# A change to a kernel

A Trainium2 kernel in raw Bass for eight cores. Each change is traced through the code before it is run; then its result is given, and at the end why.

## The inputs

From the reference program:

~~~python
kernel_name = 'mk_vit_tower_d1_tok_img768_r4_cf57db'
~~~

The reference program's inputs, by name, type and shape, before any split over the cores:

~~~text
x: float32 [32, 96, 96, 3]
L0_tok_W: float32 [768, 192]
L0_tok_b: float32 [192]
L0_tok_emb_table: float32 [38, 192]
L0_attn_w_qkv: float32 [576, 192]
L0_attn_w_proj: float32 [192, 192]
L0_attn_b_proj: float32 [192]
L0_ffn_ln1_g: float32 [192]
L0_ffn_ln1_b: float32 [192]
L0_ffn_in_proj_w: float32 [576, 192]
L0_ffn_in_proj_b: float32 [576]
L0_ffn_out_proj_w: float32 [192, 192]
L0_ffn_out_proj_b: float32 [192]
L0_ffn_ln2_g: float32 [192]
L0_ffn_ln2_b: float32 [192]
L0_ffn_router_w: float32 [8, 192]
L0_ffn_router_b: float32 [8]
L0_ffn_w1: float32 [8, 192, 768]
L0_ffn_b1: float32 [8, 768]
L0_ffn_w2: float32 [8, 768, 192]
L0_ffn_b2: float32 [8, 192]
~~~

## The kernel

This version passes the check below. Parts that the changes do not touch are left out, as marked.

~~~python
from contextlib import ExitStack
import numpy as np
import concourse.bass as bass
from concourse import mybir
F32 = mybir.dt.float32
ALU = mybir.AluOpType
ACT = mybir.ActivationFunctionType
AX = mybir.AxisListType
CORES, IMAGES, GRID, PATCH, D = 8, 32, 6, 16, 192
OWN = IMAGES // CORES
OTHERS = IMAGES - OWN
NPATCH = GRID * GRID
TOK = NPATCH + 1
S = TOK + 1
PADS = 64 - TOK
PD = PATCH * PATCH * 3
PC = PD // 128
KB = D // 2
OT = 2
PER = OWN // OT
OR = PER * S
XT = 8
XR = OTHERS * NPATCH // XT
TILES = OT + XT
TILE_ROWS = [OR] * OT + [XR] * XT
OWN_COLS = OWN * S
COLS = OWN_COLS + OTHERS * NPATCH
H, DH = 12, 16
HU = 3
NU = H // HU
NG = NU // 2
R = HU * S
UW = 64
UNITS = IMAGES * NU
ITERS = 6
NP = H // 2
HP = 64 + S
ALPHA = float(min(np.roots([1.0, 7.0, 15.0, 13.0]).real))
BETA = 7.0 + ALPHA
SHIFT = 13.0 / ALPHA / BETA
STEP = 0.25 * ALPHA * BETA
GROUPS = 4
E, DFF = 8, 768
FC = DFF // 128
EU = E * FC
RING = 12
H_BANKS = 6
FIRST_BLOCK = 4
BLOCKS = [range(0, FIRST_BLOCK)] + [range(j, min(j + H_BANKS, EU)) for j in range(FIRST_BLOCK, EU, H_BANKS)]
KC = D // 64
SPREAD = 3
WARM_UP = 7
FILL = {(0, 9): 8, (0, 11): 10}
LATE = [(1, 11), (1, 12)]
EPS = 1e-5
SCALE = DH ** -0.5
ROOT = float(np.float32(np.sqrt(PADS)))
BIG = 3.0e38
CHUNK_TILES = 2
CHUNK_IMAGES = CHUNK_TILES * XR // NPATCH
CHUNKS = [(0, OWN, 0, OT)] + [(OWN + i * CHUNK_IMAGES, CHUNK_IMAGES, OT + i * CHUNK_TILES, CHUNK_TILES)
                              for i in range(XT // CHUNK_TILES)]
HALVES = 2
KEY_IMAGES = OWN + 2 * CHUNK_IMAGES
def key_image(img):
    return img if img < OWN else OWN + (img - OWN) % (2 * CHUNK_IMAGES)
HALF_ROWS = [slice(0, 64), slice(64, 128)]
BATCHES = [(0, OWN, g, 0) for g in range(NG)]
for chunk in range(1, len(CHUNKS)):
    first = CHUNKS[chunk][0]
    for i, n in ((0, OWN), (OWN, CHUNK_IMAGES - OWN)):
        BATCHES += [(first + i, n, g, chunk) for g in range(NG)]
def last_batch(chunk):
    return max(b for b, batch in enumerate(BATCHES) if batch[3] == chunk)
BATCH_UNITS = [n * HALVES for _, n, _, _ in BATCHES]
UNIT0 = [sum(BATCH_UNITS[:b]) for b in range(len(BATCHES))]
OWN_UNITS = OWN * NU
SUM_ROWS = HU * len(BATCHES)
SUM_COLS = max(BATCH_UNITS) * S
FIRST_SUM, LAST_SUM = 0, len(BATCHES) - 1
C_ID = 0
C_SHIFT = C_ID + 128
C_W = C_SHIFT + S
C_HEAD = C_W + 1
C_ONE = C_HEAD + HU
C_HALF = C_ONE + 128
C_STACK = C_HALF + 1
C_SEL = C_STACK + 64
C_COLS = C_SEL + 2 * SUM_ROWS - HU
def build(nc, pat_own, pat_oth, w_tok, pos, b_tok, consts, wqk1, wv1, wproj1, bproj1, wqk2, bq2, bk2, wv2, bv2,
          wproj2, bproj2, affine, affine2, router, b_router, w1, w2, b1, b2, pick, out):
    with ExitStack() as ctx:
        embedding = ExitStack()
        scoring = ExitStack()
        def sb(name, shape, stack=ctx):
            return stack.enter_context(nc.sbuf_tensor(f"{name}_sb", shape, F32))
        def sem(name):
            return ctx.enter_context(nc.semaphore(name))
        def sems(name, n):
            return [sem(f"{name}{i}") for i in range(n)]
        pt_own = sb("pt_own", [128, OT, PC, OR], embedding)
        pt_oth = sb("pt_oth", [128, XT, PC, XR], embedding)
        wtok = sb("wtok", [128, PC, D], embedding)
        posb = sb("posb", [128, 3, D], embedding)
        btok = sb("btok", [128, 3, D], embedding)
        embedding_end = nc.sbuf_base
        embedding.close()
        X = [sb(f"x_{s}", [128, NP, S]) for s in range(OWN)]
        V = [sb(f"v_{s}", [128, NP, S]) for s in range(OWN)]
        W = [sb(f"w_{s}", [128, NP, S]) for s in range(OWN)]
        gall = [sb(f"gall_{s}", [128, NP, S]) for s in range(OWN)]
        at = sb("at", [S, OWN, H, S])
        ht = sb("ht", [128, RING, OWN_COLS])
        cb = sb("cb", [128, E, OWN_COLS])
        if nc.sbuf_base < embedding_end:
            sb("embedding_rest", [128, (embedding_end - nc.sbuf_base) // 4])
        qm = sb("qm", [128, NG, IMAGES, HU, S], scoring)
        kt = sb("kt", [128, NG, KEY_IMAGES, HALVES, S], scoring)
        xt = sb("xt", [KB, 2, COLS], scoring)
        ex = sb("ex", [R, UNITS, S], scoring)
        scoring_end = nc.sbuf_base
        scoring.close()
        w2t = sb("w2t", [128, E, FC * D])
        nt = sb("nt", [KB, OT, NG, OR])
        h2 = sb("h2", [OR, OT, D])
        u = sb("u", [OR, OT, D])
        ub = sb("ub", [OR, OT, D])
        xp = sb("xp", [OR, OT, D])
        xd = sb("xd", [OR, OT, KC, 2, 64])
        hacc = sb("hacc", [OR, OT, D])
        stat2 = sb("stat2", [OR, OT, 6])
        mv2 = sb("mv2", [OR, OT, 2])
        ve2 = sb("ve2", [OR, OT])
        rs2 = sb("rs2", [OR, OT])
        xn2 = sb("xn2", [OR, OT, D])
        x2 = [sb("x2a", [KB, OWN_COLS]), sb("x2b", [KB, OWN_COLS])]
        qm2 = sb("qm2", [128, NG, OWN, HU, S])
        v2 = sb("v2", [S, OWN, NU * UW])
        ot = sb("ot", [128, OT, NG, OR])
        xm = sb("xm", [128, KC, OWN_COLS])
        lg = sb("lg", [OR, OT, 2 * E])
        top8 = sb("top8", [OR, OT, 8])
        top2 = sb("top2", [OR, OT, 8])
        lrep = sb("lrep", [OR, OT, 2 * E])
        chosen = sb("chosen", [OR, OT, E])
        pe8 = sb("pe8", [OR, OT, E])
        psel = sb("psel", [OR, OT, E])
        psum1 = sb("psum1", [OR, OT])
        pinv1 = sb("pinv1", [OR, OT])
        cmb = sb("cmb", [OR, OT, E])
        yt = sb("yt", [128, KC, OWN_COLS])
        outs = sb("outs", [OR, OT, D])
        ex2 = sb("ex2", [R, OT, 2 * GROUPS, TOK])
        mx2, zs2, rz2 = [sb(n, [R, OT, 2 * GROUPS]) for n in ("mx2", "zs2", "rz2")]
        if nc.sbuf_base < scoring_end:
            sb("scoring_rest", [128, (scoring_end - nc.sbuf_base) // 4])
        assert nc.sbuf_base >= scoring_end
        kt2 = sb("kt2", [128, NG, OWN, HALVES, S])
        cst = sb("cst", [128, C_COLS])
        ident = cst[:, C_ID:C_ID + 128]
        shift_eye = cst[0:HP, C_SHIFT:C_SHIFT + S]
        wcol = cst[0:R, C_W:C_W + 1]
        sel = [cst[0:R, C_SEL + SUM_ROWS - (b + 1) * HU:C_SEL + 2 * SUM_ROWS - (b + 1) * HU] for b in range(len(BATCHES))]
        head = [cst[:, C_HEAD + h:C_HEAD + h + 1] for h in range(HU)]
        minus_half = cst[:, C_HALF:C_HALF + 1]
        stack = cst[:, C_STACK:C_STACK + 64]
        ones = cst[:, C_ONE:C_ONE + R]
        w1t = sb("w1t", [128, E, FC // 2, KC, 128])
        cmbt = sb("cmbt", [128, OWN_COLS])
        wqk = [[sb(f"wqk{l}{k}", [KB, 2 * NG, 128]) for k in range(2)] for l in range(2)]
        wv = [[sb(f"wv{l}{k}", [KB, (D, NU * UW)[l]]) for k in range(2)] for l in range(2)]
        wproj = [sb(f"wproj{l}", [(KB, 128)[l], NG, D]) for l in range(2)]
        bproj = [sb(f"bproj{l}", [OR, D]) for l in range(2)]
        bq = sb("bq", [128, NG, HU])
        bk = sb("bk", [128, NG])
        bv = sb("bv", [S, NU * UW])
        aff = sb("aff", [KB, 4])
        aff2 = sb("aff2", [128, 2 * KC])
        wr = sb("wr", [64, KC, E])
        br = sb("br", [OR, E])
        b1t = sb("b1t", [128, E, FC])
        b2t = sb("b2t", [128, D])
        pickt = sb("pickt", [128, E, 128])
        hown = sb("hown", [OR, OT, D])
        hx = sb("hx", [XR, 2, D])
        xn = sb("xn", [128, 2, D])
        stats = sb("stats", [128, 2, 6])
        mv = sb("mv", [128, 2, 2])
        veps = sb("veps", [128, 2])
        rstd = sb("rstd", [128, 2])
        mx = sb("mx", [R, UNITS])
        zs = sb("zs", [R, UNITS])
        zr = sb("zr", [R, UNITS])
        rz = sb("rz", [R, UNITS])
        rowsum = sb("rowsum", [R, UNITS])
        an = sb("an", [R, OWN, NU, S])
        vs = sb("vs", [S, OWN, D])
        ubd = sb("ubd", [128, OWN, NP, 2 * DH])
        red = sb("red", [R, 2])
        diag, fin = sb("diag", [R, 2, R]), sb("fin", [R, 3])
        cinv = sb("cinv", [R, 1])
        idle = sb("idle", [128, 256])
        ps = ctx.enter_context(nc.psum_tensor("ps", [128, 8, 512], F32))
        bank = [ps[:, i, :] for i in range(8)]
        emb_bank, qk_bank, tr_bank, sc_bank, cs_bank = bank[0:2], bank[2:4], bank[4], bank[5:7], bank[7]
        at_bank = tr_bank, emb_bank[1]
        U_ORDER = [OWN - 1, *range(OWN - 1)]
        u_bank = [qk_bank[0], qk_bank[1], sc_bank[1], cs_bank]
        inv_bank = [bank[0], bank[1], bank[4], bank[5]]
        chain_bank = [bank[0:4], bank[4:8]]
        pair_bank = [ps[:, 2:4, :], ps[:, 6:8, :]]
        spread_bank = [bank[5], bank[6], bank[2]]
        h_bank, y_bank, out_bank = [bank[0], bank[1], bank[3], bank[4], bank[2], bank[5]], bank[7], [bank[4], bank[0]]
        tok_in, consts_in, pos_in = sems("tok_in", 2), sem("consts_in"), sem("pos_in")
        patches_in = sems("patches_in", OT + XT)
        qk1_in, attn1_in, attn2_in, moe_in, w1_in, w2_in = (sem("qk1_in"), sem("attn1_in"), sem("attn2_in"), sem("moe_in"),
                                                           sem("w1_in"), sem("w2_in"))
        out_done = sem("out_done")
        idle_ready = sem("idle_ready")
        pos_ready, zeroed, zeroed2, cls_done = sem("pos_ready"), sem("zeroed"), sem("zeroed2"), sem("cls_done")
        dve_step = sem("dve_step")
        var2_done, veps2_done, rstd2_done = sems("var2_done", OT), sems("veps2_done", OT), sems("rstd2_done", OT)
        var_done, veps_done, rstd_done = sem("var_done"), sem("veps_done"), sem("rstd_done")
        emb_ps, h_done, xn_done, xt_ps, xt_sb = sem("emb_ps"), sem("h_done"), sem("xn_done"), sem("xt_ps"), sem("xt_sb")
        qk_ps, qk_sb = sem("qk_ps"), sem("qk_sb")
        sc_ps, sub_done, exp_done, rz_done, en_done, cs_ps = (sem("sc_ps"), sem("sub_done"), sem("exp_done"), sem("rz_done"),
                                                              sem("en_done"), sem("cs_ps"))
        an_done, at_ps, at_sb, gram_ps, gram_sb = sem("an_done"), sem("at_ps"), sem("at_sb"), sem("gram_ps"), sem("gram_sb")
        v_ps, v_sb, u_ps, u_sb = sem("v_ps"), sem("v_sb"), sem("u_ps"), sem("u_sb")
        diag_done, spread_ps, cinv_done = sem("diag_done"), sem("spread_ps"), sem("cinv_done")
        x_done, half_ps, r_done, vw_done = (sems("x_done", OWN), sems("half_ps", OWN), sems("r_done", OWN),
                                            sems("vw_done", OWN))
        zeroed3 = sem("zeroed3")
        nt_ps, nt_sb, proj_ps = sem("nt_ps"), sem("nt_sb"), sem("proj_ps")
        hown_b, h2_done, u_done, ub_done, xn2_done = sem("hown_b"), sem("h2_done"), sem("u_done"), sem("ub_done"), sem("xn2_done")
        x2_ps, x2_sb, qk2_ps, qk2_sb0, qk2_sb1 = sem("x2_ps"), sem("x2_sb"), sem("qk2_ps"), sem("qk2_sb0"), sem("qk2_sb1")
        v2_ps, v2_sb = sems("v2_ps", OT), sem("v2_sb")
        sc2_ps, sub2_done, exp2_done, an2_done = sem("sc2_ps"), sem("sub2_done"), sem("exp2_done"), sem("an2_done")
        at2_ps, at2_sb, ot_ps, ot_sb, mix_ps = (sem("at2_ps"), sem("at2_sb"), sem("ot_ps"),
                                                          sem("ot_sb"), sem("mix_ps"))
        xp_done, xm_n, xm_ps, xm_sb, router_ps, lsh_done, pe8_done = (sem("xp_done"), sem("xm_n"), sem("xm_ps"), sem("xm_sb"),
                                                                      sem("router_ps"), sem("lsh_done"), sem("pe8_done"))
        cmb_done, cmbt_ps, cmbt_sb, cb_ps, cb_sb0, cb_sb1 = (sem("cmb_done"), sem("cmbt_ps"), sem("cmbt_sb"), sem("cb_ps"),
                                                             sem("cb_sb0"), sem("cb_sb1"))
        h_ps, gelu_done, hc_done, down_done, yt_sb, yo_ps, outs_done = (
            sem("h_ps"), sem("gelu_done"), sem("hc_done"), sem("down_done"), sem("yt_sb"), sem("yo_ps"),
            sem("outs_done"))
        hacc_done = sem("hacc_done")
        cmbt_zero = sem("cmbt_zero")
        block = ctx.enter_context(nc.Block())
        GROUP_PIECES = HALVES + HU
        QK_PIECES = NG * GROUP_PIECES
        class Steps:
            def __init__(self, eng, sem_):
                self.eng, self.sem, self.n = eng, sem_, 0
            def done(self, ins):
                self.n += 1
                ins.then_inc(self.sem, 1)
            def wait(self):
                self.eng.wait_ge(self.sem, self.n)
        def cols(i):
            return slice(i * OR, (i + 1) * OR) if i < OT else slice(OWN_COLS + (i - OT) * XR, OWN_COLS + (i - OT + 1) * XR)
        def wide(ap, n):
            return ap.unsqueeze(2).to_broadcast([ap.shape[0], ap.shape[1], n])
        def pairs(b):
            return b[0:HP, 0:NP * S].rearrange("p (a n) -> p a n", n=S)
        def images_of(t):
            return range(t * PER, (t + 1) * PER)
        def unit_view(b, n, w=S):
            return b[0:R, 0:n * w].rearrange("p (a n) -> p a n", n=w)
        PE_ORDER = ("E0 E1 E2 T0 E3 T1 Q0 T2 E4 T3 S0 Q1 E5 M0 M1 S1 T4 E6 S2 T5 M2 M3 Q2 E7 M4 M5 S3 T6 E8 S4 T7 M6 M7 "
                    "Q3 E9 S5 T8 M8 M9 S6 T9 M10 M11 Q4 A0 M12 A1 M13 S7 A2 A3 V0 S8 V1 G0 G1 M14 M15 M16 M17 G2 G3").split()
        DVE_ORDER = ("F0 F1 B0 F2 B1 F3 B2 B3 F4 S0 S1 B4 N0 N1 F5 S2 S3 B5 N2 N3 F6 S4 S5 B6 N4 N5 F7 S6 S7 B7 N6 N7 F8 S8 S9 "
                     "B8 N8 N9 F9 S10 S11 B9 N10 N11 S12 S13 A0 N12 N13 S14 S15 N14 N15 S16 S17 N16 N17 G0 G1").split()
        ACT_ORDER = ("T0 T1 Q0 T2 T3 X0 X1 Q1 T4 X2 X3 T5 X4 X5 Q2 T6 X6 X7 T7 X8 X9 Q3 T8 X10 X11 T9 X12 X13 Q4 A0 A1 X14 X15 "
                     "A2 A3 V0 X16 X17 V1").split()
        POOL_ORDER = "R0 R1 R2 R3 R4 C0 N0 N1 R5 N2 N3 R6 N4 N5 R7 N6 N7 R8 N8 N9 R9 N10 N11 N12 N13 N14 N15 N16 N17".split()
        LAG = 1
        SEQUENCE = []
# ... lines 280 to 284 left out
        def spread_copy(copy, i):
            n = min(SPREAD, E - i * SPREAD)
            return copy(cb[:, i * SPREAD:i * SPREAD + n, :],
                        spread_bank[i][:, 0:n * OWN_COLS].rearrange("p (e n) -> p e n", e=n))
        def run_sequence(inverse, chain):
            for kind, t, k in SEQUENCE:
                if kind == "I":
                    inverse(t, k)
                else:
                    chain(t, k)
        def run_experts(units, down, chain):
            for n, block_units in enumerate(BLOCKS):
                units(block_units)
                if n == 0:
                    chain(1, 11)
                    chain(1, 12)
                elif down:
                    down(BLOCKS[n - 1])
            if down:
                down(BLOCKS[-1])
        def run(order, steps):
            for step in order:
                steps[step[0]](int(step[1:]))
# ... lines 308 to 347 left out
        def _(pe):
            mm = nc.tensor.matmul
            def tr(dst, src, n):
                return nc.tensor.transpose(dst, src, ident[0:n, 0:n])
            def keep_busy(free_bank, n):
                for _ in range(n):
                    mm(free_bank[:, 0:128], idle[:, 0:128], idle[:, 0:128], start=True, stop=True)
            pe.wait_ge(idle_ready, 1)
            for b in (0, 1, 4, 5):
                mm(bank[b][:, 0:256], idle[:, 0:128], idle[:, :], start=True, stop=True)
            def embed(i):
                if i > 0:
                    pe.wait_ge(patches_in[i], 16)
                if i >= 2:
                    pe.wait_ge(h_done, i - 1)
                m = TILE_ROWS[i]
                for k in range(PC):
                    if i == 0 and k % (PC // 2) == 0:
                        pe.wait_ge(tok_in[k // (PC // 2)], 32)
                    src = pt_own[:, i, k, :] if i < OT else pt_oth[:, i - OT, k, :]
                    last = mm(emb_bank[i % 2][0:m, 0:D], src, wtok[:, k, :], start=(k == 0), stop=(k == PC - 1))
                last.then_inc(emb_ps, 1)
            def turn(i):
                if i == 0:
                    pe.wait_ge(consts_in, 16)
                pe.wait_ge(xn_done, i + 1)
                if i >= 1:
                    pe.wait_ge(xt_sb, i)
                m = TILE_ROWS[i]
                tr(tr_bank[0:KB, 0:m], xn[0:m, i % 2, 0:KB], m)
                tr(tr_bank[0:KB, 128:128 + m], xn[0:m, i % 2, KB:D], m).then_inc(xt_ps, 1)
# ... lines 379 to 404 left out
                        last = mm(sc_bank[g][0:R, c:c + HALVES * S], qm[:, g, img + i, :, :].rearrange("p h n -> p (h n)"),
                                  kt[:, g, key_image(img + i), :, :].rearrange("p k n -> p (k n)"), start=True, stop=True)
                    last.then_inc(sc_ps, 1)
            def sums(b):
                pe.wait_ge(en_done, b + 1)
                n = BATCH_UNITS[b]
                mm(cs_bank[0:SUM_ROWS, 0:n * S], sel[b], ex[:, UNIT0[b]:UNIT0[b] + n, :].rearrange("p u n -> p (u n)"),
                   start=(b == FIRST_SUM), stop=(b == LAST_SUM)).then_inc(cs_ps, 1)
            def own_at(s):
                pe.wait_ge(an_done, 2)
                if s == 0:
                    pe.wait_ge(xt_sb, TILES)
                    pe.wait_ge(h_done, TILES)
                elif s >= 2:
                    pe.wait_ge(at_sb, s - 1)
                for t in range(NU):
                    last = tr(at_bank[s % 2][0:S, t * R:(t + 1) * R], an[:, s, t, :], R)
                last.then_inc(at_ps, 1)
            def own_v(half):
                if half == 0:
                    pe.wait_ge(attn1_in, ATTN1_IN)
                    pe.wait_ge(qk_sb, QK_PIECES * len(CHUNKS))
                for i in range(PER):
                    s = half * PER + i
                    dst = qk_bank[half][0:S, i * D:(i + 1) * D]
                    tok = slice(s * S, (s + 1) * S)
                    mm(dst, xt[:, 0, tok], wv[0][0][:, :], start=True, stop=False)
                    last = mm(dst, xt[:, 1, tok], wv[0][1][:, :], start=False, stop=True)
                last.then_inc(v_ps, 1)
            def own_gram(s):
                pe.wait_ge(at_sb, s + 1)
                if s == 1:
                    pe.wait_ge(at_sb, OWN)
                if s >= 2:
                    pe.wait_ge(gram_sb, s - 1)
                for h in range(H):
                    p, rows = h // 2, slice(h % 2 * 64, h % 2 * 64 + S)
                    last = mm(emb_bank[s % 2][rows, p * S:(p + 1) * S], at[:, s, h, :], at[:, s, h, :], start=True, stop=True)
                last.then_inc(gram_ps, 1)
            def own_u(i):
                s = U_ORDER[i]
                if i == 0:
                    pe.wait_ge(v_sb, OT)
                for h in range(H):
                    p, rows = h // 2, slice(h % 2 * 64, h % 2 * 64 + S)
                    last = mm(u_bank[i][rows, p * DH:(p + 1) * DH], at[:, s, h, :], vs[:, s, h * DH:(h + 1) * DH],
                              start=True, stop=True)
                last.then_inc(u_ps, 1)
            run(PE_ORDER, {"E": embed, "T": turn, "Q": qk, "S": scores, "M": sums, "A": own_at, "G": own_gram, "V": own_v})
            pe.wait_ge(diag_done, 2)
            mm(sc_bank[0][0:R, 0:2 * R], ones[0:R, :], diag[:, :, :].rearrange("p a n -> p (a n)"), start=True, stop=True)\
                .then_inc(spread_ps, 1)
            for i in range(2):
                own_u(i)
            def half_step(s, k):
                n = k // 2
                if k % 2 == 0:
                    pe.wait_ge(x_done[s], n + 1)
                    left, right = X[s], X[s]
                else:
                    pe.wait_ge(vw_done[s], 2 * (n + 1))
                    left, right = V[s], W[s]
                for h in range(H):
                    p, rows = h // 2, slice(h % 2 * 64, h % 2 * 64 + S)
                    last = mm(inv_bank[s][rows, p * S:(p + 1) * S], left[rows, p, :], right[rows, p, :], start=True, stop=True)
                last.then_inc(half_ps[s], 1)
            def project(src, l, t, dst):
                for g in range(NG):
                    last = mm(dst, src[:, t, g, :], wproj[l][:, g, :], start=(g == 0), stop=(g == NG - 1))
                return last
            def features(t, dst):
                tr(dst[0:KB, 0:OR], xn2[:, t, 0:KB], OR)
                return tr(dst[0:KB, OR:2 * OR], xn2[:, t, KB:D], OR)
            def values2(t, i):
                tok = slice((t * PER + i) * S, (t * PER + i + 1) * S)
                dst = chain_bank[t][1][0:S, i * 256:(i + 1) * 256]
                mm(dst, x2[0][:, tok], wv[1][0][:, :], start=True, stop=False)
                mm(dst, x2[1][:, tok], wv[1][1][:, :], start=False, stop=True).then_inc(v2_ps[t], 1)
            def chain(t, k):
                C = chain_bank[t]
                tok = slice(t * OR, (t + 1) * OR)
                images = range(t * PER, (t + 1) * PER)
                if k == 0:
                    pe.wait_ge(u_sb, 2 * OWN)
                    for s in images:
                        pe.wait_ge(x_done[s], ITERS + 1)
                    for s in images:
                        for p in range(NP):
                            g, j = p // 3, p % 3
                            c = g * OR + s % PER * S
                            last = mm(C[0][j * 32:(j + 1) * 32, c:c + S], ubd[0:HP, s, p, :], X[s][0:HP, p, :], start=True, stop=True)
                    last.then_inc(nt_ps, 1)
                if k == 1:
                    pe.wait_ge(nt_sb, t + 1)
                    project(nt, 0, t, C[1][0:OR, 0:D]).then_inc(proj_ps, 1)
                if k == 3:
                    pe.wait_ge(xn2_done, t + 1)
                    features(t, C[0]).then_inc(x2_ps, 1)
                if k == 4:
                    pe.wait_ge(x2_sb, 2 * (t + 1))
                    if t == 0:
                        pe.wait_ge(attn2_in, ATTN2_IN)
                    for g in range(NG):
                        for kind in range(2):
                            dst = C[2 + g][:, kind * OR:(kind + 1) * OR]
                            mm(dst, wqk[1][0][:, 2 * g + kind, :], x2[0][:, tok], start=True, stop=False)
                            last = mm(dst, wqk[1][1][:, 2 * g + kind, :], x2[1][:, tok], start=False, stop=True)
                        last.then_inc(qk2_ps, 1)
                    values2(t, 0)
                if k == 5:
                    for g, ready in enumerate((qk2_sb0, qk2_sb1)):
                        pe.wait_ge(ready, (HALVES + HU) * (t + 1))
                        if g == t == 0:
                            pe.wait_ge(zeroed2, 1)
                        for s in images:
                            c = s % PER * HALVES * S
                            last = mm(C[2 + g][0:R, c:c + HALVES * S], qm2[:, g, s, :, :].rearrange("p h n -> p (h n)"),
                                      kt2[:, g, s, :, :].rearrange("p k n -> p (k n)"), start=True, stop=True)
                    last.then_inc(sc2_ps, 1)
                    values2(t, 1)
                if k == 6:
                    pe.wait_ge(v2_sb, t + 1)
                    for s in images:
                        pe.wait_ge(an2_done, s + 1)
                        for i in range(NU):
                            last = tr(C[s % PER][0:TOK, i * R:(i + 1) * R], an[:, s, i, 0:TOK], R)
                        last.then_inc(at2_ps, 1)
                if k == 7:
                    pe.wait_ge(at2_sb, PER * (t + 1))
                    for g in range(NG):
                        for s in images:
                            for half in range(2):
                                i = 2 * g + half
                                c = (g * PER + s % PER) * R
                                last = mm(C[2][half * 64:half * 64 + 64, c:c + R],
                                          v2[0:TOK, s, i * UW:(i + 1) * UW],
                                          at[0:TOK, s, i * HU:(i + 1) * HU, :].rearrange("p h n -> p (h n)"), start=True, stop=True)
                    last.then_inc(ot_ps, 1)
                if k == 8:
                    pe.wait_ge(ot_sb, HU * (t + 1))
                    project(ot, 1, t, C[0][0:OR, 0:D]).then_inc(mix_ps, 1)
                if k == 9:
                    pe.wait_ge(xm_n, t + 1)
                    for c in range(KC):
                        last = tr(C[1][:, c * OR:(c + 1) * OR], xd[:, t, c, :, :].rearrange("p i n -> p (i n)"), OR)
                    last.then_inc(xm_ps, 1)
                if k == 10:
                    pe.wait_ge(xm_sb, KC * (t + 1))
                    if t == 0:
                        pe.wait_ge(moe_in, MOE_IN)
                    for c in range(KC):
                        last = mm(C[2][0:OR, 0:E], xm[0:64, c, tok], wr[:, c, :], start=(c == 0), stop=(c == KC - 1))
                    last.then_inc(router_ps, 1)
                if k == 11:
                    pe.wait_ge(cmb_done, t + 1)
                    tr(C[2][0:E, 0:OR], cmb[:, t, :], OR).then_inc(cmbt_ps, 1)
                if k == 12:
                    pe.wait_ge(cmbt_sb, OT)
                    for e in range(E):
                        i = e % SPREAD * OWN_COLS
                        last = mm(spread_bank[e // SPREAD][:, i:i + OWN_COLS], pickt[:, e, :], cmbt[:, :], start=True, stop=True)
                        if e % SPREAD == SPREAD - 1 or e == E - 1:
                            last.then_inc(cb_ps, 1)
            def hidden(units):
                for j in range(units.start, units.stop, 2):
                    e, f = j // FC, j % FC
                    if j == 0:
                        pe.wait_ge(w1_in, 16 * E)
                    if j == FIRST_BLOCK:
                        pe.wait_ge(cmbt_sb, OT)
                        pe.wait_ge(cb_sb0, 2)
                    if j >= H_BANKS:
                        pe.wait_ge(gelu_done, j + 2 - H_BANKS)
                    for c in range(KC):
                        for i, rows in enumerate(HALF_ROWS):
                            last = mm(h_bank[(j + i) % H_BANKS][:, 0:OWN_COLS], w1t[rows, e, f // 2, c, :], xm[rows, c, :],
                                      start=(c == 0), stop=(c == KC - 1))
                            if c == KC - 1:
                                last.then_inc(h_ps, 1)
            def down(units):
                if units.start == 0:
                    pe.wait_ge(w2_in, 16 * E)
                    for c in range(KC):
                        mm(y_bank[0:64, c * OWN_COLS:(c + 1) * OWN_COLS], b2t[:, c * 64:(c + 1) * 64], cmbt[:, :],
                           start=(c == 0), stop=False)
                for j in range(units.start, units.stop, 2):
                    pe.wait_ge(hc_done, j + 2)
                    for c in range(KC):
                        for i, rows in enumerate(HALF_ROWS):
                            e, f = (j + i) // FC, (j + i) % FC
                            last = mm(y_bank[rows, c * OWN_COLS:(c + 1) * OWN_COLS], w2t[:, e, f * D + c * 64:f * D + (c + 1) * 64],
                                      ht[:, (j + i) % RING, :], start=(j == 0 and i == 1 and c == 0), stop=(j + 2 == EU and c == KC - 1))
                            if c == KC - 1:
                                last.then_inc(down_done, 1)
            def inverse(t, k):
                for s in images_of(t):
                    half_step(s, k)
                if t == 0 and k < 2:
                    own_u(2 + k)
            def busy_chain(t, k):
                keep_busy(bank[3], FILL.get((t, k), 0))
                chain(t, k)
            run_sequence(inverse, busy_chain)
            run_experts(hidden, down, busy_chain)
            for t in range(OT):
                pe.wait_ge(yt_sb, t + 1)
                tok = slice(t * OR, (t + 1) * OR)
                for c in range(KC):
                    last = mm(out_bank[t][0:OR, c * 64:(c + 1) * 64], yt[:, c, tok], stack, start=True, stop=True)
                last.then_inc(yo_ps, 1)
        @block.scalar
        def _(act):
            def copy(dst, src, scale=1.0):
                return nc.scalar.activation(dst, src, ACT.Copy, scale=scale)
            def turned(i):
                act.wait_ge(xt_ps, i + 1)
                m = TILE_ROWS[i]
                copy(xt[:, :, cols(i)], tr_bank[0:KB, 0:256].rearrange("p (k n) -> p k n", k=2)[:, :, 0:m]).then_inc(xt_sb, 1)
            def qk(chunk):
                first, n, _, _ = CHUNKS[chunk]
                toks = (0, S) if chunk == 0 else (1, TOK)
                width = n * (toks[1] - toks[0])
                if chunk == 0:
                    act.wait_ge(consts_in, 16)
                    act.wait_ge(zeroed, 2)
                if chunk >= 3:
                    act.wait_ge(sc_ps, last_batch(chunk - 2) + 1)
                for g in range(NG):
                    act.wait_ge(qk_ps, chunk * NG + g + 1)
                    keys, queries = [qk_bank[g][:, i * width:(i + 1) * width].rearrange("p (b n) -> p b n", b=n) for i in range(2)]
                    for half, rows in enumerate(HALF_ROWS):
                        place = key_image(first)
                        copy(kt[rows, g, place:place + n, half, toks[0]:toks[1]], keys[rows]).then_inc(qk_sb, 1)
                    for h in range(HU):
                        copy(qm[:, g, first:first + n, h, toks[0]:toks[1]], queries, head[h]).then_inc(qk_sb, 1)
            def exp(b):
                act.wait_ge(sub_done, b + 1)
                part = ex[:, UNIT0[b]:UNIT0[b] + BATCH_UNITS[b], :]
                nc.scalar.activation(part, part, ACT.Exp, scale=SCALE).then_inc(exp_done, 1)
            def own_at(s):
                act.wait_ge(at_ps, s + 1)
                copy(at[:, s, :, :], at_bank[s % 2][0:S, 0:H * S].rearrange("p (h n) -> p h n", n=S)).then_inc(at_sb, 1)
            def own_v(half):
                act.wait_ge(v_ps, half + 1)
                copy(vs[:, half * PER:(half + 1) * PER, :],
                     qk_bank[half][0:S, 0:PER * D].rearrange("p (s n) -> p s n", s=PER)).then_inc(v_sb, 1)
            run(ACT_ORDER, {"T": turned, "Q": qk, "X": exp, "A": own_at, "V": own_v})
            def inverse(t, k):
                if t == k == 0:
                    act.wait_ge(cinv_done, 1)
                    act.wait_ge(gram_sb, OWN)
                    for s in (1, 3):
                        copy(X[s][0:HP, :, :], gall[s][0:HP, :, :], cinv[0:HP, :]).then_inc(x_done[s], 1)
                if k % 2 == 1:
                    for s in images_of(t):
                        act.wait_ge(half_ps[s], k + 1)
                        copy(X[s][0:HP, :, :], pairs(inv_bank[s]), STEP).then_inc(x_done[s], 1)
            def affine_out(dst, src, c, done):
                nc.scalar.activation(dst, src, ACT.Identity, bias=aff[:, c + 1:c + 2], scale=aff[:, c:c + 1]).then_inc(done, 1)
            def chain(t, k):
                C = chain_bank[t]
                tok = slice(t * OR, (t + 1) * OR)
                images = slice(t * PER, (t + 1) * PER)
                if k == 0:
                    act.wait_ge(nt_ps, t + 1)
                    copy(nt[:, t, :, :], C[0][0:KB, 0:NG * OR].rearrange("p (g n) -> p g n", g=NG)).then_inc(nt_sb, 1)
                if k == 3:
                    act.wait_ge(x2_ps, t + 1)
                    if t == 0:
                        act.wait_ge(attn2_in, ATTN2_IN)
                    affine_out(x2[0][:, tok], C[0][0:KB, 0:OR], 0, x2_sb)
                    affine_out(x2[1][:, tok], C[0][0:KB, OR:2 * OR], 2, x2_sb)
                if k == 4:
                    act.wait_ge(qk2_ps, NG * t + 1)
                    keys, queries = [C[2][:, i * OR:(i + 1) * OR].rearrange("p (b n) -> p b n", n=S) for i in range(2)]
                    if t == 0:
                        act.wait_ge(zeroed2, 1)
                    for half, rows in enumerate(HALF_ROWS):
                        nc.scalar.activation(kt2[rows, 0, images, half, :], keys[rows], ACT.Identity, bias=bk[rows, 0:1])\
                            .then_inc(qk2_sb0, 1)
                    for h in range(HU):
                        nc.scalar.activation(qm2[:, 0, images, h, :], queries, ACT.Identity, bias=bq[:, 0, h:h + 1], scale=head[h])\
                            .then_inc(qk2_sb0, 1)
                if k == 5:
                    act.wait_ge(sub2_done, t + 1)
                    nc.scalar.activation(ex2[:, t, :, :], ex2[:, t, :, :], ACT.Exp, scale=SCALE).then_inc(exp2_done, 1)
                if k == 6:
                    for i in range(PER):
                        act.wait_ge(at2_ps, PER * t + i + 1)
                        copy(at[0:TOK, t * PER + i, :, :], C[i][0:TOK, 0:H * S].rearrange("p (h n) -> p h n", n=S))\
                            .then_inc(at2_sb, 1)
                if k == 9:
                    act.wait_ge(xm_ps, t + 1)
                    if t == 0:
                        act.wait_ge(moe_in, MOE_IN)
                    for c in range(KC):
                        nc.scalar.activation(xm[:, c, tok], C[1][:, c * OR:(c + 1) * OR], ACT.Identity,
                                             bias=aff2[:, 2 * c + 1:2 * c + 2], scale=aff2[:, 2 * c:2 * c + 1]).then_inc(xm_sb, 1)
                if k == 10:
                    act.wait_ge(lsh_done, t + 1)
                    nc.scalar.activation(pe8[:, t, :], lg[:, t, 0:E], ACT.Exp).then_inc(pe8_done, 1)
                if k == 11:
                    act.wait_ge(cmbt_ps, t + 1)
                    if t == 0:
                        act.wait_ge(cmbt_zero, 1)
                    copy(cmbt[0:E, tok], C[2][0:E, 0:OR]).then_inc(cmbt_sb, 1)
                if k == 12:
                    for i in range(0, -(-E // SPREAD), 2):
                        act.wait_ge(cb_ps, i + 1)
                        spread_copy(copy, i).then_inc(cb_sb0, 1)
            def gelu(units):
                for j in units:
                    e, f = j // FC, j % FC
                    act.wait_ge(h_ps, j + 1)
                    if j >= RING:
                        act.wait_ge(down_done, j - RING + 1)
                    nc.scalar.activation(ht[:, j % RING, :], h_bank[j % H_BANKS][:, 0:OWN_COLS], ACT.Gelu, bias=b1t[:, e, f:f + 1])\
                        .then_inc(gelu_done, 1)
            run_sequence(inverse, chain)
            run_experts(gelu, None, chain)
            act.wait_ge(down_done, EU)
            for t in range(OT):
                tok = slice(t * OR, (t + 1) * OR)
                copy(yt[:, :, tok], y_bank[:, 0:KC * OWN_COLS].rearrange("p (c n) -> p c n", c=KC)[:, :, tok]).then_inc(yt_sb, 1)
        @block.vector
        def _(dve):
            VE = nc.vector
            st = Steps(dve, dve_step)
            def front(i):
                m = TILE_ROWS[i]
                pattern = 0 if i < OT else 1 + (i - OT) % 2
                h = hown[:, i, :] if i < OT else hx[:, i % 2, :]
                dve.wait_ge(emb_ps, i + 1)
                if i == 0:
                    dve.wait_ge(pos_ready, 1)
                if i >= OT + 2:
                    dve.wait_ge(xn_done, i - 1)
                VE.tensor_tensor(h, emb_bank[i % 2][0:m, 0:D], posb[0:m, pattern, :], ALU.add).then_inc(h_done, 1)
                dve.wait_ge(h_done, i + 1)
                st.done(VE.bn_stats(stats[0:m, i % 2, :], h))
                st.wait()
                VE.bn_aggr(mv[0:m, i % 2, :], stats[0:m, i % 2, :]).then_inc(var_done, 1)
            def back(i):
                m, p = TILE_ROWS[i], i % 2
                h = hown[:, i, :] if i < OT else hx[:, p, :]
                dve.wait_ge(rstd_done, i + 1)
                if i >= 2:
                    dve.wait_ge(xt_ps, i - 1)
                VE.tensor_scalar(xn[0:m, p, :], h, mv[0:m, p, 0:1], rstd[0:m, p:p + 1], ALU.subtract, ALU.mult).then_inc(xn_done, 1)
            def shift(b):
                n, u0 = BATCH_UNITS[b], UNIT0[b]
                src = unit_view(sc_bank[b % 2], n)
                dve.wait_ge(sc_ps, b + 1)
                st.done(VE.tensor_reduce(mx[:, u0:u0 + n], src, axis=AX.X, op=ALU.max))
                st.wait()
                VE.tensor_tensor(ex[:, u0:u0 + n, :], src, wide(mx[:, u0:u0 + n], S), ALU.subtract).then_inc(sub_done, 1)
            def norm(b):
                n, u0 = BATCH_UNITS[b], UNIT0[b]
                us = slice(u0, u0 + n)
                dve.wait_ge(exp_done, b + 1)
                st.done(VE.tensor_reduce(zs[:, us], ex[:, us, :], axis=AX.X, op=ALU.add))
                st.wait()
                st.done(VE.scalar_tensor_tensor(zr[:, us], ex[:, us, S - 1], float(PADS - 1), zs[:, us], ALU.mult, ALU.add))
                st.wait()
                VE.reciprocal(rz[:, us], zr[:, us]).then_inc(rz_done, 1)
                dve.wait_ge(rz_done, b + 1)
                st.done(VE.tensor_tensor(rowsum[:, us], zr[:, us], rz[:, us], ALU.mult))
            def own_a(_):
                for g in range(NG):
                    dve.wait_ge(en_done, g + 1)
                    units = ex[:, UNIT0[g]:UNIT0[g] + BATCH_UNITS[g], :].rearrange("p (s k) n -> p s k n", k=HALVES)
                    st.done(VE.tensor_scalar(an[:, :, g * HALVES:(g + 1) * HALVES, :], units, wcol, None, ALU.mult))
                st.wait()
                for g in range(NG):
                    pad = an[:, :, g * HALVES:(g + 1) * HALVES, S - 1]
                    VE.tensor_scalar(pad, pad, ROOT, None, ALU.mult).then_inc(an_done, 1)
            def own_g(s):
                dve.wait_ge(gram_ps, s + 1)
                VE.tensor_copy(gall[s][0:HP, :, :], pairs(emb_bank[s % 2])).then_inc(gram_sb, 1)
            def own_u(i):
                s = U_ORDER[i]
                if i == 0:
                    dve.wait_ge(zeroed3, 1)
                dve.wait_ge(u_ps, i + 1)
                for h in range(2):
                    rows = slice(h * 64, h * 64 + S)
                    VE.tensor_copy(ubd[rows, s, :, h * DH:(h + 1) * DH],
                                   u_bank[i][rows, 0:NP * DH].rearrange("p (a n) -> p a n", n=DH)).then_inc(u_sb, 1)
            VE.memset(idle[:, :], 0.0).then_inc(idle_ready, 1)
            st.done(VE.memset(red[:, :], 0.0))
            dve.wait_ge(consts_in, 16)
            run(DVE_ORDER, {"F": front, "B": back, "S": shift, "N": norm, "A": own_a, "G": own_g})
            st.wait()
            st.done(VE.tensor_reduce(red[:, 0:1], rowsum[:, :], axis=AX.X, op=ALU.max))
            st.wait()
            VE.tensor_scalar(diag[:, 0, :], ident[0:R, 0:R], red[:, 0:1], None, ALU.mult).then_inc(diag_done, 1)
            dve.wait_ge(cs_ps, len(BATCHES))
            st.done(VE.tensor_reduce(red[0:SUM_ROWS, 1:2], cs_bank[0:SUM_ROWS, 0:SUM_COLS], axis=AX.X, op=ALU.max))
            st.wait()
            VE.tensor_scalar(diag[:, 1, :], ident[0:R, 0:R], red[:, 1:2], None, ALU.mult).then_inc(diag_done, 1)
            for s in range(2, OWN):
# ... lines 806 to 830 left out
            def moments(t, src, after_, count):
                dve.wait_ge(after_, count)
                st.done(VE.bn_stats(stat2[:, t, :], src))
                st.wait()
                VE.bn_aggr(mv2[:, t, :], stat2[:, t, :]).then_inc(var2_done[t], 1)
            def normalize(t, dst, src, nth, done):
                dve.wait_ge(rstd2_done[t], nth)
                VE.tensor_scalar(dst, src, mv2[:, t, 0:1], rs2[:, t:t + 1], ALU.subtract, ALU.mult).then_inc(done, 1)
            def chain(t, k):
                C = chain_bank[t]
# ... lines 841 to 929 left out
            def weigh(units):
                if units.start == 0:
                    dve.wait_ge(cb_sb0, 2)
                    dve.wait_ge(cb_sb1, 1)
                for j in units:
                    dve.wait_ge(gelu_done, j + 1)
                    VE.tensor_tensor(ht[:, j % RING, :], ht[:, j % RING, :], cb[:, j // FC, :], ALU.mult).then_inc(hc_done, 1)
# ... lines 937 to 945 left out
        def _(pool):
            G = nc.gpsimd
            def inv_sqrt(dst, ve, var, nth, var_done, veps_done, rstd_done):
                pool.wait_ge(var_done, nth)
                G.tensor_scalar(ve, var, EPS, None, ALU.add).then_inc(veps_done, 1)
                pool.wait_ge(veps_done, nth)
                G.tensor_tensor(dst, ve, minus_half[0:dst.shape[0], :], ALU.pow).then_inc(rstd_done, 1)
            def tile(i):
                m, p = TILE_ROWS[i], i % 2
                inv_sqrt(rstd[0:m, p:p + 1], veps[0:m, p:p + 1], mv[0:m, p, 1:2], i + 1, var_done, veps_done, rstd_done)
            def softmax(b):
                us = slice(UNIT0[b], UNIT0[b] + BATCH_UNITS[b])
                pool.wait_ge(rz_done, b + 1)
                G.tensor_tensor(ex[:, us, :], ex[:, us, :], wide(rz[:, us], S), ALU.mult).then_inc(en_done, 1)
            def class_token(_):
                pool.wait_ge(qk_sb, QK_PIECES)
                for g in range(NG):
                    G.tensor_copy(qm[:, g, OWN:, :, 0], qm[:, g, 0, :, 0].unsqueeze(1).to_broadcast([128, OTHERS, HU]))\
                        .then_inc(cls_done, 1)
                    G.tensor_copy(kt[:, g, OWN:, :, 0], kt[:, g, 0, :, 0].unsqueeze(1).to_broadcast([128, KEY_IMAGES - OWN, HALVES])).then_inc(cls_done, 1)
# ... lines 966 to 978 left out
            def inverse(t, k):
                if k % 2 == 0:
                    for s in images_of(t):
                        pool.wait_ge(x_done[s], k // 2 + 1)
                        G.tensor_tensor(V[s][0:HP, :, :], X[s][0:HP, :, :], shift_eye.unsqueeze(1).to_broadcast([HP, NP, S]), ALU.add)\
                            .then_inc(r_done[s], 1)
            def chain(t, k):
                if k in (1, 2, 8):
                    nth = (1, 2, 8).index(k) + 1
                    inv_sqrt(rs2[:, t:t + 1], ve2[:, t:t + 1], mv2[:, t, 1:2], nth, var2_done[t], veps2_done[t], rstd2_done[t])
                if k == 2:
                    pool.wait_ge(attn2_in, ATTN2_IN)
                    pool.wait_ge(u_done, t + 1)
                    G.tensor_tensor(ub[:, t, :], u[:, t, :], bproj[1][:, :], ALU.add).then_inc(ub_done, 1)
                if k == 8:
                    pool.wait_ge(xp_done, t + 1)
                    G.tensor_tensor(hacc[:, t, :], h2[:, t, :], xp[:, t, :], ALU.add).then_inc(hacc_done, 1)
            run_sequence(inverse, chain)
def core_images(c):
    return [(c * OWN + i) % IMAGES for i in range(IMAGES)]
def kernel(**inputs):
# ... lines 1000 to 1004 left out
    def by_feature(rows):
        return rows.reshape(rows.shape[0], PC, 128).transpose(2, 1, 0)
# ... lines 1007 to 1019 left out
    consts[:, C_STACK:C_STACK + 64] = np.tile(np.eye(64, dtype=f), (2, 1))
# ... lines 1021 to 1031 left out
    UF = HU * DH
    def qk_columns(w):
        o = np.zeros((w.shape[1], 2 * NG, 128), f)
        for g in range(NG):
            for kind in range(2):
                for half in range(2):
                    r0 = (1 - kind) * D + (2 * g + half) * UF
                    o[:, 2 * g + kind, half * 64:half * 64 + UF] = w[r0:r0 + UF].T
        return o
    def qk_layout(w):
        return qk_columns(w)
    def v_dense(w):
        return w[2 * D:].T
    def proj_dense(w):
        return w.T.reshape(NG, KB, D).transpose(1, 0, 2)
    def v_layout(w):
        o = np.zeros((w.shape[1], NU, UW), f)
        o[:, :, 0:UF] = w[2 * D:].T.reshape(w.shape[1], NU, UF)
        return o.reshape(w.shape[1], NU * UW)
    def proj_layout(w):
        o = np.zeros((2, 64, NG, D), f)
        o[:, 0:UF] = w.T.reshape(NG, 2, UF, D).transpose(1, 2, 0, 3)
        return o.reshape(128, NG, D)
# ... lines 1055 to 1064 left out
    for n, name in enumerate(("g", "b")):
# ... lines 1066 to 1068 left out
        for c in range(KC):
            affine2[:, 2 * c + n] = np.tile(v2[c * 64:(c + 1) * 64], 2)
# ... lines 1071 to 1073 left out
    shared = {
        "w_tok": a["L0_tok_W"].reshape(PC, 128, D).transpose(1, 0, 2), "pos": pos, "b_tok": b_tok, "consts": consts,
        "wqk1": qk_layout(wq), "wv1": v_dense(wq), "wproj1": proj_dense(a["L0_attn_w_proj"]),
        "bproj1": np.tile(a["L0_attn_b_proj"], (OR, 1)),
        "wqk2": qk_layout(wi), "bq2": bq2, "bk2": bk2, "wv2": v_layout(wi),
        "bv2": np.tile(v_layout(bi.reshape(3 * D, 1)), (S, 1)),
        "wproj2": proj_layout(a["L0_ffn_out_proj_w"]), "bproj2": np.tile(a["L0_ffn_out_proj_b"], (OR, 1)), "affine": affine,
        "affine2": affine2, "router": a["L0_ffn_router_w"].T.reshape(KC, 64, E).transpose(1, 0, 2), "b_router": np.tile(a["L0_ffn_router_b"], (OR, 1)),
# ... lines 1082 to 1096 left out
    aps = {k: nc.dram_tensor(k, v.shape, F32, kind="ExternalInput").ap() for k, v in in_maps[0].items()}
    out = nc.dram_tensor("out", (OWN, TOK, D), F32, kind="ExternalOutput").ap()
# ... lines 1099 to 1102 left out
~~~

## The check

Each version is built for the chip and then run in the instruction-level simulator with its race detector on. The run must end, and the outputs must be finite and agree with the reference within bounds. A version can fail by a data race, a semaphore race, a deadlock, NaN or inf, wrong values, a read of memory that it has not written, or a refusal by the build. The simulator fills memory that was never written with NaN and refuses most reads of bytes that still belong to an earlier tile.

## Change 1, to the kernel above

~~~diff
--- before.py
+++ after.py
@@ -50,7 +50,7 @@
 KC = D // 64
 SPREAD = 3
 WARM_UP = 7
-FILL = {(0, 9): 8, (0, 11): 10}
+FILL = {(0, 9): 8, (0, 11): 10, (1, 11): 4}
 LATE = [(1, 11), (1, 12)]
 EPS = 1e-5
 SCALE = DH ** -0.5
~~~

### Trace

1. The diff has one hunk. `FILL` gains the key `(1, 11)` with value 4. `FILL` is read only by `busy_chain` on the PE, through `keep_busy(bank[3], FILL.get((t, k), 0))`. The places touched are PSUM bank 3, columns 0:128, and the SBUF tile `idle` as a source. No semaphore, shape or tag changes.

2. Operands. `keep_busy` issues `mm(free_bank[:, 0:128], idle[:, 0:128], idle[:, 0:128], start=True, stop=True)`. It is a 128x128 product of F32 data from SBUF, 512 bytes per partition inside one 2 KiB bank. `idle` is `[128, 256]`, written by `VE.memset(idle[:, :], 0.0).then_inc(idle_ready, 1)`, and the PE waits `pe.wait_ge(idle_ready, 1)` before its first instruction. The operands are legal and the source is written. The result of each fill is zero.

3. Where is `(1, 11)` issued? `LATE = [(1, 11), (1, 12)]` names it as late, and `run_experts` calls `chain(1, 11)` after `units(block_units)` when `n == 0`. The PE calls `run_experts(hidden, down, busy_chain)`, so the four fills are issued right after `hidden(range(0, 4))`. The construction of `SEQUENCE` is left out, but this call is printed and needs nothing from it.

4. Which banks does `hidden(range(0, 4))` write? `h_bank` is `[bank[0], bank[1], bank[3], bank[4], bank[2], bank[5]]` and the index is `(j + i) % H_BANKS` with `H_BANKS = 6`.
   - j=0: i=0 writes bank 0 and i=1 writes bank 1.
   - j=2: i=0 writes `h_bank[2]`, which is bank 3, and i=1 writes bank 4.
   
   `OWN_COLS` is 4 x 38 = 152, so unit 2 lies in bank 3, columns 0:152. Its last matmul increments `h_ps` to 3 or beyond.

5. Who reads bank 3 afterwards? On the ACT engine `gelu(range(0, 4))` does, for j=2, `act.wait_ge(h_ps, 3)` and then `nc.scalar.activation(ht[:, 2, :], h_bank[2][:, 0:OWN_COLS], ACT.Gelu, ...)`. It reads columns 0:152 of bank 3. The fill writes columns 0:128 of the same bank on all four quadrants.

6. Does any PE wait lie between unit 2's matmuls and the fills that would show gelu 2 finished?
   - In `hidden`, `if j >= H_BANKS: pe.wait_ge(gelu_done, j + 2 - H_BANKS)` is skipped for j=0 and j=2.
   - `if j == FIRST_BLOCK` needs j=4, which is the next block.
   - `busy_chain` runs `keep_busy` before `chain(t, k)`, so `pe.wait_ge(cmb_done, t + 1)` comes after the fills.
   
   No wait exists there. Even `cmb_done` of 2 is counted for the router's weights and is not `gelu_done`. The earliest later gate on gelu is at j=6, `gelu_done >= 2`; for the bank's own next use at j=8 it is `gelu_done >= 4`.

7. Could h_ps order it the other way? ACT's wait on `h_ps >= 3` orders unit 2's matmuls before the read. It says nothing about PE instructions issued after them. The fills carry no increment, and ACT does not wait for them before this read either. Write and read are unordered in both directions.

8. Timing. The PE issues the four fills directly behind the unit 3 matmuls. ACT must finish gelu 0 and gelu 1 first, in its strict FIFO, before gelu 2. The Trainium skill's ScalarE page puts an ACTIVATE near 0.28 us plus 0.83 ns per element, and a switch of table set near 2.7 us. The overlap or early overwrite is therefore likely. The Trainium skill's PSUM page states that a TensorE write and a ScalarE read on one bank and quadrant together are a collision, and asks for a semaphore guard by bank.

9. Value effect, if the race were not reported: `start=True` overwrites columns 0:128 of unit 2's pre-activation with zeros. Gelu would then see only the bias for 128 of 152 token columns, and the outputs would be off in expert 0, f=2. This fault follows from the same access.

10. The existing fills. `(0, 9)` and `(0, 11)` use the same `bank[3]` on the t=0 chain. Hidden units are issued only in `run_experts`, after `run_sequence`, so those two precede any hidden value in bank 3. The `(1, 11)` fill is the first one placed while bank 3 is live.

11. Other places. The fills touch neither `y_bank` (bank 7) nor `C[2]` for t=1 (bank 6), and `chain(1, 12)` writes banks 5, 6 and 2. No count on any semaphore moves, so no wait is starved and no deadlock follows.

12. Weighing. The unordered pair is the PE write of bank 3 by the four fills against ACT's gelu read of unit 2. It exists on every schedule since no semaphore joins them, and a race detector meets it before the final comparison of values. Wrong values rank second. The forecast is a data race on PSUM bank 3.

Verdict before the run: it fails with a data race (chance of passing: 2 in 100).

### Result

The version failed with a data race.

~~~text
PsumBankConflict: PSUM bank conflict (core 0): Activation READ(ps) and the earlier PE WRITE(ps) both use PSUM bank 3, partitions 0-31, and nothing orders them: the earlier instruction is PE instruction #1050 and engine Activation is only synchronized with PE instructions through #1045.
Prior Instruction I-1374 :  PE Matmult out=[dt.float32@ps_set+1536:[[4096, 128], [1, 128]]] in=[dt.float32@idle_sb_set:[[256, 128], [1, 128]], dt.float32@idle_sb_set:[[256, 128], [1, 128]]] start_tensor_calc=True stop_tensor_calc=True tile_size=(128, 128) tile_position=(0, 0) 
Current Instruction I-1964 : ACT Activation wait:S[h_ps]>=3 out=[dt.float32@ht_sb_set+304:[[1824, 128], [1, 152]]] in=[dt.float32@ps_set+1536:[[4096, 128], [1, 152]], dt.float32@b1t_sb_set+2:[[48, 128], [1, 1]], 1, 0] func=ActivationFunctionType.Gelu  update:S[gelu_done]++1
~~~

## Trying a fix

Steps 5 to 7 found this fault. Offset `+1536` is bank 3, and #1045 is unit 2's third `h_ps` increment. Unit 3's last matmul is #1046, so #1050 is the fourth fill. Bank 5 serves instead: `xm_sb` already covers its last read.

~~~diff
--- before.py
+++ after.py
@@ -603,5 +603,5 @@
                     own_u(2 + k)
             def busy_chain(t, k):
-                keep_busy(bank[3], FILL.get((t, k), 0))
+                keep_busy(bank[3] if t == 0 else bank[5], FILL.get((t, k), 0))
                 chain(t, k)
             run_sequence(inverse, busy_chain)
~~~

The first hidden block writes banks 0, 1, 3 and 4, so bank 5 holds no live unit. `chain(1, 10)` waits for `xm_sb` at 6, after ACT's reads of bank 5, and `chain(1, 12)` later overwrites it with `start=True` in PE order. No count or space changes. The risk is the left-out `SEQUENCE`, which likely places `(1, 10)` before the experts, and an unprinted reader of bank 5. Both seem unlikely. Chance of passing: 94 in 100.

The patched version passed the check.

The pass confirms that moving the `(1, 11)` fills off bank 3 cures the fault; the patched version was not run on a chip. All four fills stay and no wait is added. "unit 2's third `h_ps` increment" is false: each unit increments `h_ps` once, and unit 2's is the third of all. That `(1, 10)` comes before the experts in `SEQUENCE`, and that no unprinted reader of bank 5 stands in the way, were guesses at left-out lines. A wait on `gelu_done` before the fills would also order them.

## Why change 1 failed

A semaphore that one engine raises covers only its instructions up to the increment; a later write to a bank and quadrant that another engine has still to read must be ordered after that read, by a wait on the reader or on something that itself follows the read. The message's "nothing orders them" and the guard by bank on the Trainium skill's PSUM page are this rule. Before the change the next printed PE write to bank 3 was unit 8's, behind `pe.wait_ge(gelu_done, j + 2 - H_BANKS)`. A chip would be exposed to the collision error and wrong reads that the page describes (not run).

The trace in hindsight. The forecast was right, by the true cause. Step 6 decided it, and its figures for j=6 and j=8 recount correctly. One sentence of that step is false: the earliest later gate on gelu is not at j=6. `pe.wait_ge(cmbt_sb, OT)` in `chain(1, 12)` comes sooner, and the ACT copy for t=1 that it waits for stands behind gelu 0 to 3 in ACT's queue. That wait still follows the fills, so the forecast is unaffected.

The result settles that the unordered pair is reported; the message names partitions 0-31 where step 5 named all four quadrants. The zeroed values of step 9 were not run. They come from the same access, which the patched version no longer makes. Step 8's timing is an estimate. Step 10 rests partly on the left-out `SEQUENCE` and on unprinted readers of bank 3 in the t=0 chain.

To carry over. When a filler matmul is added to a PE stream, check whether its scratch bank holds a result that another engine has yet to read at that exact point, and find the PE wait on that reader; the producer's own semaphore does not cover PE writes issued after it.
